# A change to a kernel

A Trainium2 kernel in raw Bass. Each change is traced through the code before it is run; then its result is given, and at the end why.

## The kernel

This version passes the check below. Parts that the changes do not touch are left out, as marked.

~~~python
import concourse.bass as bass
from concourse import mybir
from contextlib import ExitStack
fp32 = mybir.dt.float32
bf16 = mybir.dt.bfloat16
i32 = mybir.dt.int32
u32 = mybir.dt.uint32
ALU = mybir.AluOpType
ACT = mybir.ActivationFunctionType
AX = mybir.AxisListType
def gps_layer(nc, x, src_col, src_row, edge_attr, u_in, W1, b1, W2, b2, WqkvT, bqkv, WprojT, bproj, temperature,
              routerT, ew1, eb1, ew2, eb2, out):
    N, C = x.shape
    P = 125
    T = N // P
    EA = edge_attr.shape[1]
    ET = src_col.shape[1]
    CH = 16
# ... lines 19 to 23 left out
    SR = 16
    OR = 32
    PRE = 4
    XC = 5
# ... lines 28 to 30 left out
    H = temperature.shape[0]
    D = C // H
    E = ew1.shape[0]
    OFF = 16
    QC = OFF * D // 128
    LF = 16 + D + 1
    VE = D + 1
    VW = 64
# ... lines 39 to 45 stand in the diff
    NBK = (T - 1) // BPB + 1
    BANK = 512
    LN_EPS = 1e-5
    EPS2 = 1e-24
    SC = float(D) ** 0.25
# ... lines 51 to 53 left out
    with ctx:
        def sb(name, shape, dt=fp32):
            return ctx.enter_context(nc.sbuf_tensor(name, shape, dt))
        def sem(name):
            return ctx.enter_context(nc.semaphore(name))
        tables = [nc.dram_tensor(f"edge_sums{k}", (TROWS, TW), fp32, kind="Internal").ap() for k in range(G4)]
        hpre_dram = nc.dram_tensor("hpre_rows", (T * 128, MC * P), fp32, kind="Internal").ap()
        routed = nc.dram_tensor("routed_rows", (E * REG + 128, XF), fp32, kind="Internal").ap()
        youts = nc.dram_tensor("expert_outputs", (2 * N, C), fp32, kind="Internal").ap()
        x_res = sb("x_res", [P, T, C])
# ... lines 64 to 70 left out
        edges = sb("edges", [128, 2, CH, F])
        same = sb("same", [128, SR, 128])
# ... lines 73 to 75 left out
        ones = sb("ones", [128, 128])
        ident = sb("ident", [128, 128])
        upper = sb("upper", [P, P])
# ... lines 79 to 94 left out
        sq_half = sb("sq_half", [128, 1])
        bias3 = sb("bias3", [3, NBR, C], bf16)
        ones3 = sb("ones3", [3, P], bf16)
# ... lines 98 to 110 stand in the diff
        r1_off = [0]
        def carve(shape, dt=fp32, parts=None, at=None):
            n = 1
            for s in shape[1:]:
                n *= s
            words = (n + 1) // 2 if dt == bf16 else n
            o = r1_off[0] if at is None else at
            if at is None:
                r1_off[0] += words
            assert o + words <= 16500, o + words
            v = r1[0:shape[0], o:o + words]
            if dt != fp32:
                v = v.bitcast(dt)
                if dt == bf16:
                    v = v[:, 0:n]
            if len(shape) == 3:
                v = v.rearrange("p (a b) -> p a b", a=shape[1])
            elif len(shape) == 4:
                v = v.rearrange("p (a b c) -> p a b c", a=shape[1], b=shape[2])
            elif len(shape) == 5:
                v = v.rearrange("p (a b c d) -> p a b c d", a=shape[1], b=shape[2], c=shape[3])
            return v
# ... lines 133 to 154 left out
        r2 = carve([P, 2, H])
        rr = carve([P, 2, H])
        rq = carve([P, 2, H])
# ... lines 158 to 194 stand in the diff
        e_end = carve([128, E])
        past = carve([128, NS, E])
        pasts = carve([128, NS, E])
# ... lines 198 to 200 left out
        xs = carve([128, SB, XF])
# ... lines 202 to 205 left out
        y_idx = carve([128, SB], u32)
        FT = 5
        rank8 = sb("rank8", [P, E])
# ... lines 209 to 220 left out
        def bank(b, parts=128, a=0, z=BANK):
            return ps[0:parts, b * BANK + a:b * BANK + z]
# ... lines 223 to 228 left out
        consts = sem("consts")
# ... lines 230 to 245 left out
        mean_ready = sem("mean_ready")
# ... lines 247 to 278 left out
        hpre_stored = [sem(f"hpre_stored{h}") for h in range(2)]
# ... lines 280 to 301 left out
        hpre_back = [sem(f"hpre_back{h}") for h in range(2)]
        ha_ps = sem("ha_ps")
        hsum_ready = sem("hsum_ready")
# ... lines 305 to 315 stand in the diff
        lg_ready = sem("lg_ready")
        sh_ready = sem("sh_ready")
        ex_ready = sem("ex_ready")
# ... lines 319 to 329 stand in the diff
        eh_ps = sem("eh_ps")
        hT_ready = sem("hT_ready")
        w1_copied = sem("w1_copied")
# ... lines 333 to 336 left out
        yb_loaded = [sem(f"yb_loaded{g}") for g in range(T // FT)]
# ... lines 338 to 341 left out
        def wait(eng, s, n):
            if not (isinstance(n, int) and n <= 0):
                eng.wait_ge(s, n)
        def hold(eng, s, n):
            if isinstance(n, int):
                wait(eng, s, n)
            else:
                eng.wait_ge(s, n)
                eng.sem_inc(gate)
        def tiles(body, behind, between=()):
            between = dict(between)
            for t in range(T + behind):
                if t in between:
                    between[t]()
                body(t, t % 2, t // 2)
# ... lines 357 to 378 left out
        def outputs_of(g):
            if g < 2:
                at_ = (srow[:, :, :].rearrange("p h c -> p (h c)").bitcast(fp32), sums[:, :, :].rearrange("p r f -> p (r f)"))[g]
# ... lines 382 to 403 left out
        def _(sp):
# ... lines 405 to 417 left out
            for k in range(G4):
                sp.dma_start(tables[k].rearrange("(p r) f -> p (r f)", p=128), zero_rows).then_inc(tables_zeroed[k], 16)
            xv = x.rearrange("(p t) c -> p t c", p=P)
            def load_x(c):
                for a, z in PARTS:
                    sp.dma_start(x_res[a:z, c * XC:(c + 1) * XC, :], xv[a:z, c * XC:(c + 1) * XC, :]).then_inc(x_loaded[c], 16)
            def load_late(dst, s, slow=False):
                sp.dma_start(dst, s, allow_slow_non_contiguous=slow).then_inc(w_loaded, 16)
            load_rows(1)
            load_edges(1)
            sp.wait_ge(bias_ready, 1)
            for m in range(3):
                sp.dma_start(bias3[m:m + 1, :, :], bparts[:, m, :]).then_inc(bias_spread, 16)
# ... lines 431 to 451 left out
            sp.wait_ge(same_ready, ET)
            sp.wait_ge(dedup_ps, NGR)
            for k in range(G4):
                sp.wait_ge(added[k], 16 * NGR)
                for a, z in PARTS:
                    sp.dma_start(table_sb(k)[a:z], tables[k][0:N, :].rearrange("(p t) f -> p t f", p=P)[a:z]).then_inc(tables_back[k], 16)
            hv = hpre_dram.rearrange("(t p) c -> t p c", p=128)
            def load_hpre(t, u, k):
                if not inside(t):
                    return
                wait(sp, hsum_ready, t - 1)
                sp.dma_start(hpre2[:, u, :], hv[bass.ds(t, 1), :, :].rearrange("a p c -> (a p) c")).then_inc(hpre_back[u], 16)
            sp.wait_ge(x1_ready, T)
            sp.wait_ge(hpre_stored[0], 16 * (T // 2 + 1))
            sp.wait_ge(hpre_stored[1], 16 * (T // 2))
            load_hpre(0, 0, 0)
            load_hpre(1, 1, 0)
            for k in range(KC):
# ... lines 470 to 485 stand in the diff
                    wait(sp, ys_ready, s - (SB - 1))
                    wait(sp, idx_ready, s - (SB - 1))
                    sp.dma_start(xs[:, h, :], routed[bass.ds(row, 128), :]).then_inc(xs_loaded[h], 16)
            steps(sp, load_steps, SB, 0)
            for h in range(SB):
                sp.wait_ge(ys_stored[h], 16 * ((NS - h + SB - 1) // SB))
            sp.wait_ge(ey_ps, NS)
            for g in range(T // FT):
                for a, z in PARTS:
                    sp.dma_start(outputs_of(g)[a:z, 0, :, :], youts[0:N, :]
                                 .rearrange("(p t) c -> p t c", p=P)[a:z, g * FT:(g + 1) * FT, :]).then_inc(yb_loaded[g], 16)
            for g in range(0, T // FT, 2):
                sp.wait_ge(yb_added, g + 1)
                for a, z in PARTS:
                    sp.dma_start(out.rearrange("(p t) c -> p t c", p=P)[a:z, g * FT:(g + 1) * FT, :],
                                 x_res[a:z, g * FT:(g + 1) * FT, :]).then_inc(stored, 16)
            sp.wait_ge(stored, 32 * (T // FT))
        @block.gpsimd
        def _(pool):
            n = [0]
            def iota(v, pattern, cm=0):
                pool.iota(v, pattern, base=0, channel_multiplier=cm,
                          allow_small_or_imprecise_dtypes=True).then_inc(consts, 1)
            pool.memset(edges[:, :, :, EA:F], 1.0).then_inc(edges_one, 1)
            pool.memset(zeros[:, :], 0.0).then_inc(consts, 1)
            pool.iota(spare_row[:, :], [[0, 1]], base=N, channel_multiplier=1,
                      allow_small_or_imprecise_dtypes=True).then_inc(consts, 1)
# ... lines 513 to 523 stand in the diff
            pool.iota(pad_rows[:, C + 1:XF], [[0, 1]], base=2 * N, channel_multiplier=1,
# ... lines 525 to 536 stand in the diff
            for lo, w in ((2 * LF - 1, SC2), (LF + 16, 1.0), (LF, SC4), (LF - 1, SC2), (16, 1.0)):
                pool.affine_select(out=mask[:, :], in_=mask[:, :], compare_op=ALU.is_ge, fill=w, base=-lo,
                                   pattern=[[0, 2 * VE]], channel_multiplier=1).then_inc(pool_step, 1)
                n[0] += 1
                pool.wait_ge(pool_step, n[0])
            pool.affine_select(out=mask[:, 0:VE], in_=mask[:, 0:VE], compare_op=ALU.is_ge, fill=0.0, base=LF - 1,
                               pattern=[[0, VE]], channel_multiplier=-1).then_inc(consts, 1)
            pool.affine_select(out=mask[:, VE:2 * VE], in_=mask[:, VE:2 * VE], compare_op=ALU.is_ge, fill=0.0, base=-LF,
                               pattern=[[0, VE]], channel_multiplier=1).then_inc(consts, 1)
# ... lines 546 to 553 left out
            pool.memset(vn[:, :, :, D:VE], 1.0 / N).then_inc(mix_init, 1)
            pool.memset(last[:, :, :, LF - 1:LF], 1.0).then_inc(mix_init, 1)
            pool.sem_inc(mix_init)
            for g in range(NGR):
# ... lines 558 to 560 left out
                for k in range(G4):
                    j = g * G4 + k
                    if g == 0:
                        pool.wait_ge(tables_zeroed[k], 16)
                    wait(pool, added[k], 16 * g)
                    pool.indirect_dma_start(out=tables[k], out_offset=bass.IndirectOffsetOnAxis(ap=addr[:, j:j + 1], axis=0),
# ... lines 567 to 590 stand in the diff
                    hold(pool, idx_ready, s + 1)
                    pool.indirect_dma_start(out=youts, out_offset=bass.IndirectOffsetOnAxis(ap=y_idx[:, h:h + 1], axis=0),
                                            in_=ys[:, h, :], in_offset=None, bounds_check=2 * N - 1, oob_is_err=False).then_inc(ys_stored[h], 16)
            steps(pool, scatter_outputs, SB, 0)
        @block.scalar
        def _(act):
# ... lines 597 to 604 left out
            xv = x.rearrange("(p t) c -> p t c", p=P)
# ... lines 606 to 608 left out
            def sums_copy(g):
# ... lines 610 to 613 left out
                act.activation(sums[:, r0:r0 + G4, 0:F], bank(b, 128, c0, c0 + G4 * F).rearrange("p (k f) -> p k f", k=G4),
                               ACT.Copy).then_inc(sums_ready, 1)
            def x_sums(c):
                act.wait_ge(x_loaded[c], 32)
                for t in range(c * XC, (c + 1) * XC):
                    act.activation(x_dev[:, t % XC, :], x_res[:, t, :], ACT.Copy, accum_out=x_sum[:, t:t + 1]).then_inc(x_stats, 1)
                act.wait_ge(x_stats, c * (2 * XC + 2) + XC)
                here = slice(c * XC, (c + 1) * XC)
                act.activation(neg_mean[:, here], x_sum[:, here], ACT.Copy, scale=-1.0 / C).then_inc(x_stats, 1)
            def x_squares(c):
                here = slice(c * XC, (c + 1) * XC)
# ... lines 625 to 629 left out
                act.activation(rstd[:, here], rstd[:, here], ACT.Copy, scale=1.0 / C, bias=LN_EPS).then_inc(x_stats, 1)
                act.wait_ge(x_stats, (c + 1) * (2 * XC + 2))
                act.activation(rstd[:, here], rstd[:, here], ACT.Sqrt).then_inc(std_ready, 1)
# ... lines 633 to 683 left out
            def q_root(t, u):
# ... lines 685 to 687 left out
                act.activation(rr[:, u, :], r2[:, u, :], ACT.Sqrt).then_inc(qroot_ready, 1)
            def attn_copy(t, u):
# ... lines 690 to 692 left out
                act.activation(attnT[:, u, :, :], bank(7, 128, 0, KC * P).rearrange("p (k c) -> p k c", k=KC),
                               ACT.Copy).then_inc(attnT_ready, 1)
            def pass2(t, u, k):
                if inside(t):
                    for j in range(NJ):
                        rows = 2 * LF if j == H else 128
                        if j < NJ - 1:
                            wait(act, grp_ps[j % 2], split(t, j))
                            wait(act, y_added, t * (H // 2 + 1) + max(j // 2 - 1, 0))
                            act.activation(phT[0:rows, j // 2 % 2 * 2 + j % 2, :], bank(1 + j % 2, rows, 0, QC * P),
                                           ACT.Copy).then_inc(grp_ready[j % 2], 1)
                        else:
                            wait(act, grp_ps[j % 2], split(t, j))
                            wait(act, hpre_stored[u], k * 16)
                            act.activation(hpre[:, u, :], bank(1 + j % 2, 128, 0, MC * P), ACT.Copy).then_inc(grp_ready[j % 2], 1)
                            hold(act, grp_ready[j % 2], split(t, j))
                            act.dma_start(hpre_dram[bass.ds(t * 128, 128), :], hpre[:, u, :]).then_inc(hpre_stored[u], 16)
# ... lines 710 to 722 left out
            tiles(pass2, 2)
            for b in range(NBK):
                nb = min(BPB, T - b * BPB) * P
                act.wait_ge(aggT_ps, b + 1)
                act.activation(aggT[0:EA, b * BPB * P:b * BPB * P + nb], bank((0, 7, 5, 6)[b % 4], EA, 0, nb),
                               ACT.Copy).then_inc(aggT_ready, 1)
            def relu(t, u):
                if not inside(t):
                    return
                wait(act, hsum_ready, t + 1)
                act.activation(hs[:, u, :], hs[:, u, :], ACT.Relu).then_inc(hs_ready, 1)
# ... lines 734 to 760 stand in the diff
                s, h, nth = st
                wait(act, xs_ps, s + 1)
                wait(act, eh_ps, s - 1)
                act.activation(xsT[:, h % 2, :], bank(h % 2, 128, 0, C), ACT.Copy).then_inc(xsT_ready, 1)
            def gelu(st):
# ... lines 766 to 770 left out
                for k in range(KC):
                    z = act.activation(hT[:, h % 2, k * 128:(k + 1) * 128], bank(2 + h % 2, 128, k * 128, (k + 1) * 128), ACT.Gelu,
                                       bias=step_bias[:, k, bass.ds(s, 1)])
# ... lines 774 to 780 left out
            act.wait_ge(table_ready, 1)
# ... lines 782 to 786 left out
            for g in range(T // FT):
                for a, z in PARTS:
                    act.dma_start(outputs_of(g)[a:z, 1, :, :], youts[N:2 * N, :]
                                 .rearrange("(p t) c -> p t c", p=P)[a:z, g * FT:(g + 1) * FT, :]).then_inc(yb_loaded[g], 16)
            for g in range(1, T // FT, 2):
                act.wait_ge(yb_added, g + 1)
                for a, z in PARTS:
                    act.dma_start(out.rearrange("(p t) c -> p t c", p=P)[a:z, g * FT:(g + 1) * FT, :],
                                 x_res[a:z, g * FT:(g + 1) * FT, :]).then_inc(stored, 16)
        @block.tensor
        def _(pe):
            mm = pe.matmul
            def dedup(g):
# ... lines 800 to 803 left out
                wait(pe, sums_ready, g - 1 if g < PRE else g)
                for k in range(G4):
                    j = g * G4 + k
# ... lines 807 to 813 stand in the diff
                dedup(g)
            pe.wait_ge(wqkv_loaded, 16)
            pe.wait_ge(bias_spread, 48)
            pe.wait_ge(ones_ready, 2)
            def xT_of(t, u):
# ... lines 819 to 823 left out
                for k in range(KC):
                    m = pe.transpose(bank(0, 128, k * P, (k + 1) * P), xn[:, u, k * 128:(k + 1) * 128], ident[0:P, 0:P])
# ... lines 826 to 991 left out
            pe.wait_ge(mean_ready, 1)
# ... lines 993 to 1007 left out
            def layer2(t, u):
# ... lines 1009 to 1011 left out
                wait(pe, x2_ready, t - 1)
                for m in range(MC):
                    z = mm(bank(3 + u, P, 0, C), lhsT=hs[:, u, m * P:(m + 1) * P], rhs=w2s[:, m, :], start=(m == 0),
                           stop=(m == MC - 1))
                z.then_inc(gnn_ps, 1)
            def tok_T(t, u):
                if not inside(t):
                    return
# ... lines 1020 to 1026 stand in the diff
                    return
                wait(pe, tokr_ready, t + 1)
                wait(pe, lg_ready, t)
                for k in range(KC):
                    m = mm(bank(6, P, 0, E), lhsT=tokr[:, u, k * P:(k + 1) * P], rhs=wr[:, k, :], start=(k == 0), stop=(k == KC - 1))
                m.then_inc(lg_ps, 1)
            def gnn(t, u, k):
                ha(t, u)
                layer2(t - 1, 1 - u)
                tok_T(t - 3, 1 - u)
# ... lines 1037 to 1049 stand in the diff
                if not some(st):
                    return
                s, h, nth = st
                wait(pe, xs_loaded[h], nth * 16 + 16)
                wait(pe, xsT_ready, s - 1)
                for k in range(KC):
                    m = pe.transpose(bank(h % 2, 128, k * 128, (k + 1) * 128), xs[:, h, k * 128:(k + 1) * 128], ident[:, :])
                m.then_inc(xs_ps, 1)
            def layer(dst, xt, w, bias_row, col):
                for k in range(KC):
                    mm(dst, lhsT=xt[:, k * 128:(k + 1) * 128], rhs=w[:, k, bass.ds(col, C)], start=(k == 0), stop=False)
                return mm(dst, lhsT=ones3w[:, :], rhs=bias3[:, bias_row:bias_row + E, :].rearrange("p e c -> p (e c)")[:, bass.ds(col, C)],
# ... lines 1062 to 1095 left out
        def _(v):
            n = [0]
            def link(ins):
                n[0] += 1
                ins.then_inc(dve_step, 1)
                v.wait_ge(dve_step, n[0])
# ... lines 1102 to 1108 stand in the diff
            def compare(g):
                if g >= NGR:
                    return
# ... lines 1112 to 1114 left out
                for j in range(g * G4, (g + 1) * G4):
                    v.scalar_tensor_tensor(same[:, j % SR, :], srow[:, h, j % CH * 128:(j % CH + 1) * 128], src_f[:, j:j + 1],
                                           below[:, :], ALU.is_equal, ALU.mult, accum_out=rank[:, j:j + 1]).then_inc(same_ready, 1)
                if (g + 1) * G4 % CH == 0:
                    here = slice(c * CH, (c + 1) * CH)
                    v.wait_ge(same_ready, (c + 1) * CH)
                    link(v.scalar_tensor_tensor(rank[:, here], rank[:, here], 1.0, src_off[:, here], ALU.is_equal, ALU.mult))
                    v.tensor_scalar(addr[:, here], rank[:, here], spare_row[:, 0:1], None, ALU.add).then_inc(addr_ready, 1)
# ... lines 1123 to 1131 left out
            def x_scales(c):
                v.wait_ge(std_ready, c + 1)
                here = slice(c * XC, (c + 1) * XC)
                v.reciprocal(rstd[:, here], rstd[:, here]).then_inc(rstd_ready, 1)
            x_scales(0)
            def xn_of(t, u):
# ... lines 1138 to 1141 left out
                v.tensor_scalar(xn[:, u, :], x_res[:, bass.ds(t, 1), :].rearrange("p a c -> p (a c)"),
                                neg_mean[:, bass.ds(t, 1)], rstd[:, bass.ds(t, 1)], ALU.add, ALU.mult).then_inc(xn_ready, 1)
            def heads(ap, w):
                return ap.rearrange("p (h d) -> p h d", h=H) if w is None else ap.unsqueeze(2).to_broadcast([P, H, w])
            def keys(t, u):
# ... lines 1147 to 1150 left out
                v.tensor_reduce(ssq[:, u, :], phi[:, u, :, 0, :], AX.X, ALU.add).then_inc(ssq_ready, 1)
                wait(v, ssq_ready, t + 1)
                link(v.tensor_scalar(nm[:, u, :], ssq[:, u, :], EPS2, 1.0 / SC2, ALU.max, ALU.mult))
                v.reciprocal(r2[:, u, :], nm[:, u, :]).then_inc(rk2_ready, 1)
# ... lines 1155 to 1157 left out
                v.tensor_tensor(vr[:, u, :, 0:VE], vn[:, u, :, 0:VE], heads(r2[:, u, :], VE), ALU.mult).then_inc(vr_ready, 1)
# ... lines 1159 to 1217 left out
            def x1(t, u):
# ... lines 1219 to 1221 left out
                xv = x_res[:, bass.ds(t, 1), :].rearrange("p a c -> p (a c)")
# ... lines 1223 to 1267 left out
            v.tensor_tensor(ml.rearrange("p g (a e) -> p g a e", a=2)[:, :, :, 0:VE],
                            bank(3, 2 * LF, 0, H * VE).rearrange("p (g a e) -> p g a e", g=H // 2, a=2),
                            mask[:, :].rearrange("p (a e) -> p a e", a=2).unsqueeze(1).to_broadcast([2 * LF, H // 2, 2, VE]),
                            ALU.mult).then_inc(m_ready, 1)
# ... lines 1272 to 1277 left out
            v.tensor_tensor(w1a[EA:EA + 1, :], ps[EA:EA + 1, 7 * BANK:7 * BANK + HID], w1a[EA:EA + 1, :], ALU.add).then_inc(brow_read, 1)
# ... lines 1279 to 1281 left out
            for k in range(1, G4):
                v.wait_ge(tables_back[k], 32)
                link(v.tensor_tensor(acc[:, :, 0:F], acc[:, :, 0:F], table_sb(k)[:, :, 0:F], ALU.add))
            link(v.tensor_scalar(cmax, acc[:, :, EA], 1.0, None, ALU.max))
            link(v.reciprocal(cinv, cmax))
            v.tensor_tensor(acc[:, :, 0:EA], acc[:, :, 0:EA], cinv.unsqueeze(2).to_broadcast([P, T, EA]), ALU.mult).then_inc(mean_ready, 1)
            def hsum(t, u, k):
# ... lines 1289 to 1292 left out
                wait(v, gnn_ps, t - 1)
                v.tensor_tensor(hs[:, u, :], bank(1 + u, 128, 0, MC * P), hpre2[:, u, :], ALU.add).then_inc(hsum_ready, 1)
            def x2_of(t, u):
# ... lines 1296 to 1319 stand in the diff
                hold(v, lg_ps, t + 1)
                v.tensor_copy(lg[:, bass.ds(t, 1), :].rearrange("p a c -> p (a c)"), bank(6, P, 0, E)).then_inc(lg_ready, 1)
            def gnn(t, u, k):
                hsum(t, u, k)
                x2_of(t - 1, 1 - u)
                xl_of(t - 2, u)
# ... lines 1326 to 1409 stand in the diff
            link(v.tensor_tensor_scan(e_end, ones[:, 0:E], e_pad, 0.0, ALU.mult, ALU.add))
            link(v.tensor_tensor(past, step_row[:, :].unsqueeze(2).to_broadcast([128, NS, E]),
                                 e_end.unsqueeze(1).to_broadcast([128, NS, E]), ALU.is_ge))
            link(v.tensor_reduce(exp_f, past, AX.X, ALU.add))
            link(v.tensor_tensor(pasts, past, e_pad.unsqueeze(1).to_broadcast([128, NS, E]), ALU.mult))
            link(v.tensor_reduce(row_f, pasts, AX.X, ALU.add))
            link(v.tensor_tensor(row_f, step_row[:, :], row_f, ALU.subtract))
            link(v.scalar_tensor_tensor(row_f, exp_f, float(REG), row_f, ALU.mult, ALU.add))
            link(v.tensor_scalar(row_f, row_f, float(E * REG), None, ALU.min))
            link(v.tensor_copy(row_i[:, :], row_f[0:1, :]))
            link(v.tensor_tensor(pasts[:, :, 1:E], past[:, :, 0:E - 1], past[:, :, 1:E], ALU.subtract))
            link(v.tensor_scalar(pasts[:, :, 0:1], past[:, :, 0:1], -1.0, 1.0, ALU.mult, ALU.add))
            for k in range(KC):
                link(v.tensor_tensor(past, pasts, b1_cols[:, k, :].unsqueeze(1).to_broadcast([128, NS, E]), ALU.mult))
                link(v.tensor_reduce(step_bias[:, k, :], past, AX.X, ALU.add))
            link(v.tensor_scalar(exp_f, exp_f, float(E - 1), float(C), ALU.min, ALU.mult))
            v.tensor_copy(exp_i[:, :], exp_f[0:1, :]).then_inc(table_ready, 1)
            def w1_copy(st):
# ... lines 1428 to 1432 left out
                v.tensor_copy(w1_now[:, h % 2, :, :], ew1_s[:, :, bass.ds(col, C)]).then_inc(w1_copied, 1)
            def output_rows(st):
# ... lines 1435 to 1439 left out
                v.tensor_copy(y_idx[:, h:h + 1], xs[:, h, C + 1:XF]).then_inc(idx_ready, 1)
            def weigh(st):
# ... lines 1442 to 1446 left out
                v.tensor_scalar(ys[:, h, :], bank(6 + h % 2, 128, 0, C), xs[:, h, C:C + 1], None, ALU.mult).then_inc(ys_ready, 1)
# ... lines 1448 to 1451 left out
                    weigh(step_at(st, -1))
            v.wait_ge(table_ready, 1)
            v.wait_ge(ew_loaded, 16 * 2 * KC)
# ... lines 1455 to 1461 stand in the diff
                link(v.tensor_tensor(xv, xv, outputs_of(g)[:, 0, :, :], ALU.add))
                v.tensor_tensor(xv, xv, outputs_of(g)[:, 1, :, :], ALU.add).then_inc(yb_added, 1)
def kernel(**inputs):
# ... lines 1465 to 1491 left out
~~~

## The check

Each version is built for the chip and then run in the instruction-level simulator with its race detector on. The run must end, and the outputs must be finite and agree with the reference within bounds. A version can fail by a data race, a semaphore race, a deadlock, NaN or inf, wrong values, a read of memory that it has not written, or a refusal by the build. The simulator fills memory that was never written with NaN and refuses most reads of bytes that still belong to an earlier tile.

## Change 1, to the kernel above

~~~diff
--- before.py
+++ after.py
@@ -39,7 +39,7 @@
     SB = 6
     REG = N + 128
     NS = 2 * N // 128 + E
-    BATCHES = ((0, 8), (8, 16), (16, T))
+    BATCHES = ((0, 6), (6, 12), (12, 17), (17, 22), (22, T))
     XF = C + 2
     F = EA + 1
     BPB = 4
@@ -98,13 +98,12 @@
         ones3w = sb("ones3w", [3, 128], bf16)
         dst_row = sb("dst_row", [P, T])
         reg_start = sb("reg_start", [128, E])
-        reg_part = sb("reg_part", [128, E])
         step_row = sb("step_row", [128, NS])
         b1_cols = sb("b1_cols", [128, KC, E])
         step_bias = sb("step_bias", [128, KC, NS])
         pad_rows = sb("pad_rows", [128, XF])
-        pad_idx = sb("pad_idx", [128, E], u32)
-        row_idx = sb("row_idx", [P, 2, T], u32)
+        row_idx = sb("row_idx", [128, 2, T], u32)
+        pad_row = sb("pad_row", [1, E], i32)
         exp_i = sb("exp_i", [1, NS], i32)
         row_i = sb("row_i", [1, NS], i32)
         r1 = sb("r1", [128, 16500])
@@ -158,37 +157,35 @@
         rq2 = carve([P, 2, H])
         ry = carve([P, 2, H])
         r1_off[0] = 0
-        xl_all = carve([P, T, XF])
+        xl_all = carve([128, T, XF])
         hpre2 = carve([128, 2, MC * P])
         after_xl = r1_off[0]
         aggT = carve([EA + 1, T * P])
         cinv = carve([P, T])
         cmax = carve([P, T])
         hs = carve([128, 2, MC * P])
-        x2 = carve([P, 2, C])
-        xl = carve([P, 2, C])
         tokr = carve([128, 2, KC * P])
         st2 = carve([P, 2, 6])
         mv2 = carve([P, 2, 2])
         sd2 = carve([P, 2, 1])
+        eps_col = carve([P, 1])
         rs2 = carve([P, 2, 1])
         lg = carve([P, T, E])
-        pr = carve([P, T, E])
-        pw = carve([P, T, E])
-        eq = carve([P, T, E])
+        shifted = carve([P, T, E])
+        rest = carve([P, T, E])
         pick = carve([P, T, E])
-        slot = carve([P, T, E])
         most = max(t1 - t0 for t0, t1 in BATCHES)
-        tot_b = carve([128, E * most])
-        cumt_b = carve([128, E * most])
-        keeps = {n_: carve([128, E, n_]) for n_ in sorted({t1 - t0 for t0, t1 in BATCHES})}
-        carry = carve([128, E])
-        meta = carve([P, 2, T, 2])
-        first = carve([P, T, E])
-        second = carve([P, T, E])
-        both = carve([P, T, E])
-        top = carve([P, 2, T])
+        chosen = carve([P, 2, T, E])
+        both = carve([P, E * most])
+        upto = carve([P, E * most])
+        picked = carve([P, 2, most, E])
+        rows_f = carve([P, 2, most])
+        keeps = {n_: carve([P, E * n_]) for n_ in sorted({t1 - t0 for t0, t1 in BATCHES})}
+        carry = carve([P, E])
+        runner = carve([P, T])
         red = carve([P, T])
+        second_rows = (same[:, :, :].rearrange("p r c -> p (r c)"), edges[:, :, :, :].rearrange("p h c f -> p (h c f)"))
+        second_rows = [w[:, 0:most * XF].rearrange("p (t f) -> p t f", t=most) for w in second_rows]
         e_n = carve([128, E])
         e_i = carve([128, E], i32)
         e_pad = carve([128, E])
@@ -305,11 +302,9 @@
         hs_ready = sem("hs_ready")
         gnn_ps = sem("gnn_ps")
         x2_ready = sem("x2_ready")
-        ve2_ready = sem("ve2_ready")
+        var2_ready = sem("var2_ready")
         sd2_ready = sem("sd2_ready")
         xl_ready = sem("xl_ready")
-        xl_kept = sem("xl_kept")
-        res_ready = sem("res_ready")
         tok_ps = sem("tok_ps")
         tokr_ready = sem("tokr_ready")
         lg_ps = sem("lg_ps")
@@ -319,11 +314,18 @@
         mask_ready = sem("mask_ready")
         ranks_ps = sem("ranks_ps")
         meta_ready = sem("meta_ready")
-        meta_put = sem("meta_put")
+        rows_clear = sem("rows_clear")
+        idx_clear = sem("idx_clear")
+        second_kept = sem("second_kept")
+        pads_put = sem("pads_put")
+        residual = sem("residual")
+        table_ready = sem("table_ready")
+        routed_rows = [sem(f"routed_rows{c}") for c in range(2)]
+        spare_filled = sem("spare_filled")
         pads_ready = sem("pads_ready")
-        table_ready = sem("table_ready")
-        routed_rows = [sem(f"routed_rows{c}") for c in range(3)]
-        spare_filled = sem("spare_filled")
+        totals_ps = sem("totals_ps")
+        carry_ready = sem("carry_ready")
+        carried = sem("carried")
         xs_loaded = [sem(f"xs_loaded{h}") for h in range(SB)]
         xs_ps = sem("xs_ps")
         xsT_ready = sem("xsT_ready")
@@ -470,16 +472,21 @@
                 for dst, w in ((ew1_s, ew1), (ew2_s, ew2)):
                     sp.dma_start(dst[:, k, :].rearrange("p (e n) -> p e n", e=E),
                                  w.rearrange("e (k p) n -> k p e n", p=128)[k]).then_inc(ew_loaded, 16)
-            sp.wait_ge(consts, 20)
+            sp.wait_ge(consts, 19)
             sp.dma_start(routed[E * REG:E * REG + 128, :], pad_rows[:, :]).then_inc(spare_filled, 16)
             for t in (2, 3):
                 load_hpre(t, t % 2, 0)
             for t in range(4, T):
                 load_hpre(t, t % 2, 0)
+            sp.wait_ge(pads_ready, 1)
+            for e in range(E):
+                row = sp.value_load(pad_row[0:1, e:e + 1], min_val=0, max_val=E * REG - 128)
+                sp.dma_start(routed[bass.ds(row, 128), :], pad_rows[:, :]).then_inc(pads_put, 16)
             sp.wait_ge(table_ready, 1)
-            for c, count in ((0, T), (1, T), (2, E)):
-                sp.wait_ge(routed_rows[c], 16 * count)
+            for c in range(2):
+                sp.wait_ge(routed_rows[c], 16 * T)
             sp.wait_ge(spare_filled, 16)
+            sp.wait_ge(pads_put, 16 * E)
             def load_steps(sts):
                 for s, h, nth in filter(some, sts):
                     row = sp.value_load(row_i[0:1, bass.ds(s, 1)], min_val=0, max_val=E * REG)
@@ -513,11 +520,11 @@
             pool.memset(below[:, :], 1.0).then_inc(consts, 1)
             pool.memset(ones[:, :], 1.0).then_inc(consts, 1)
             pool.memset(ident[:, :], 0.0).then_inc(consts, 1)
-            pool.memset(upper[:, :], 0.0).then_inc(consts, 1)
-            iota(rank8[:, :], [[-1, E]])
+            pool.memset(upper[:, :], -1.0).then_inc(consts, 1)
+            pool.iota(rank8[:, :], [[-1, E]], base=E, channel_multiplier=0,
+                      allow_small_or_imprecise_dtypes=True).then_inc(consts, 1)
             iota(dst_row[:, :], [[1, T]], T)
             iota(reg_start[:, :], [[REG, E]])
-            iota(reg_part[:, :], [[0, E]], 1)
             iota(step_row[:, :], [[128, NS]])
             pool.memset(pad_rows[:, 0:C + 1], 0.0).then_inc(consts, 1)
             pool.memset(bias_more[:, :], 0.0).then_inc(bias_zeroed, 1)
@@ -525,12 +532,12 @@
                       allow_small_or_imprecise_dtypes=True).then_inc(consts, 1)
             pool.memset(mask[:, :], SC4).then_inc(consts, 1)
             pool.memset(sq_half[:, :], 1.0).then_inc(consts, 1)
-            pool.wait_ge(consts, 15)
+            pool.wait_ge(consts, 14)
             pool.affine_select(out=below[:, :], in_=below[:, :], compare_op=ALU.is_ge, fill=0.0, base=0,
                                pattern=[[-1, 128]], channel_multiplier=1).then_inc(below_ready, 1)
             pool.affine_select(out=ident[:, :], in_=ident[:, :], compare_op=ALU.not_equal, fill=1.0, base=0,
                                pattern=[[-1, 128]], channel_multiplier=1).then_inc(consts, 1)
-            pool.affine_select(out=upper[:, :], in_=upper[:, :], compare_op=ALU.is_ge, fill=1.0, base=0,
+            pool.affine_select(out=upper[:, :], in_=upper[:, :], compare_op=ALU.is_ge, fill=0.0, base=0,
                                pattern=[[-1, P]], channel_multiplier=1).then_inc(consts, 1)
             pool.affine_select(out=sq_half[:, :], in_=sq_half[:, :], compare_op=ALU.is_ge, fill=0.5, base=-D,
                                pattern=[[0, 1]], channel_multiplier=1).then_inc(consts, 1)
@@ -567,24 +574,25 @@
                                             in_=sums[:, j % OR, :], in_offset=None, compute_op=ALU.add).then_inc(added[k], 16)
             pool.wait_ge(x1_ready, T)
             pool.memset(aggT[EA:EA + 1, :], 1.0).then_inc(agg_one, 1)
+            pool.wait_ge(hpre_stored[0], 16 * (T // 2 + 1))
+            pool.wait_ge(hpre_stored[1], 16 * (T // 2))
+            pool.memset(xl_all[96:128, :, :], 0.0).then_inc(rows_clear, 1)
+            pool.wait_ge(mean_ready, 1)
+            for b in range(2):
+                pool.memset(second_rows[b][96:128, :, :], 0.0).then_inc(rows_clear, 1)
             for b, (t0, t1) in enumerate(BATCHES):
                 pool.wait_ge(meta_ready, b + 1)
-                pool.wait_ge(xl_kept, t1)
+                pool.wait_ge(second_kept, t1)
                 for c in range(2):
-                    if c == 1 and t1 == T:
-                        pool.wait_ge(pads_ready, 1)
-                        for e in range(E):
-                            pool.indirect_dma_start(out=routed,
-                                                    out_offset=bass.IndirectOffsetOnAxis(ap=pad_idx[:, e:e + 1], axis=0),
-                                                    in_=pad_rows[:, :], in_offset=None).then_inc(routed_rows[2], 16)
-                    if c == 1:
-                        pool.wait_ge(routed_rows[0], 16 * t1)
-                    pool.tensor_copy(xl_all[:, t0:t1, C:XF], meta[:, c, t0:t1, :]).then_inc(meta_put, 1)
-                    pool.wait_ge(meta_put, 2 * b + c + 1)
                     for t in range(t0, t1):
+                        rows = xl_all[:, t, :] if c == 0 else second_rows[b % 2][:, t - t0, :]
                         pool.indirect_dma_start(out=routed,
                                                 out_offset=bass.IndirectOffsetOnAxis(ap=row_idx[:, c, t:t + 1], axis=0),
-                                                in_=xl_all[:, t, :], in_offset=None).then_inc(routed_rows[c], 16)
+                                                in_=rows, in_offset=None, bounds_check=E * REG + 127,
+                                                oob_is_err=False).then_inc(routed_rows[c], 16)
+            for g in range(T // FT):
+                xv = x_res[:, g * FT:(g + 1) * FT, :]
+                pool.tensor_tensor(xv, xv, xl_all[0:P, g * FT:(g + 1) * FT, 0:C], ALU.add).then_inc(residual, 1)
             def scatter_outputs(sts):
                 for s, h, nth in filter(some, sts):
                     hold(pool, ys_ready, s + 1)
@@ -734,27 +742,31 @@
             def sd(t, u):
                 if not inside(t):
                     return
-                wait(act, ve2_ready, t + 1)
-                act.activation(sd2[:, u, :], sd2[:, u, :], ACT.Sqrt).then_inc(sd2_ready, 1)
+                wait(act, var2_ready, t + 1)
+                act.activation(sd2[:, u, :], mv2[:, u, 1:2], ACT.Sqrt, bias=eps_col[:, 0:1]).then_inc(sd2_ready, 1)
             def tok_copy(t, u):
                 if not inside(t):
                     return
                 wait(act, tok_ps, t + 1)
                 wait(act, lg_ps, t - 1)
                 act.activation(tokr[:, u, :], bank(5, 128, 0, KC * P), ACT.Copy).then_inc(tokr_ready, 1)
-                hold(act, xl_ready, t + 1)
-                act.activation(xl_all[:, bass.ds(t, 1), 0:C].rearrange("p a c -> p (a c)"), xl[:, u, :],
-                               ACT.Copy).then_inc(xl_kept, 1)
+                b = next(b for b, (t0, t1) in enumerate(BATCHES) if t < t1)
+                if t == 0:
+                    act.wait_ge(rows_clear, 3)
+                if t == BATCHES[b][0] and b >= 2:
+                    act.wait_ge(routed_rows[1], 16 * BATCHES[b - 2][1])
+                wait(act, xl_ready, t + 1)
+                act.activation(second_rows[b % 2][0:P, t - BATCHES[b][0], 0:C], xl_all[0:P, t, 0:C], ACT.Copy).then_inc(second_kept, 1)
             def gnn(t, u, k):
                 relu(t, u)
                 sd(t - 1, 1 - u)
                 tok_copy(t - 3, 1 - u)
             def exps(b):
                 t0, t1 = BATCHES[b]
-                act.wait_ge(sh_ready, b + 1)
-                act.activation(pr[:, t0:t1, :], pr[:, t0:t1, :], ACT.Exp).then_inc(ex_ready, 1)
-            tiles(gnn, 4, ((12, lambda: exps(0)), (20, lambda: exps(1))))
-            exps(2)
+                act.wait_ge(sh_ready, 2 * b + 2)
+                act.activation(runner[:, t0:t1], runner[:, t0:t1], ACT.Exp).then_inc(ex_ready, 1)
+            tiles(gnn, 4, [(t1 + 6, lambda b=b: exps(b)) for b, (t0, t1) in enumerate(BATCHES[:-1])])
+            exps(len(BATCHES) - 1)
             def xsT_copy(st):
                 if not some(st):
                     return
@@ -807,7 +819,7 @@
                     m = mm(bank(b, 128, c0 + k * F, c0 + (k + 1) * F), lhsT=same[:, j % SR, :], rhs=edges[:, h, j % CH, :],
                            start=True, stop=True)
                 m.then_inc(dedup_ps, 1)
-            pe.wait_ge(consts, 20)
+            pe.wait_ge(consts, 19)
             for b in (3, 4, 5, 6, 7):
                 mm(bank(b), lhsT=zeros[:, 0:128], rhs=zeros[:, 0:1].to_broadcast([128, BANK]), start=True, stop=False, skip_group_check=True)
             for g in range(PRE):
@@ -1020,7 +1032,7 @@
                 wait(pe, xl_ready, t + 1)
                 wait(pe, tokr_ready, t)
                 for k in range(KC):
-                    m = pe.transpose(bank(5, 128, k * P, (k + 1) * P), xl[:, u, k * 128:(k + 1) * 128], ident[0:P, 0:P])
+                    m = pe.transpose(bank(5, 128, k * P, (k + 1) * P), xl_all[0:P, t, k * 128:(k + 1) * 128], ident[0:P, 0:P])
                 m.then_inc(tok_ps, 1)
             def router(t, u):
                 if not inside(t):
@@ -1037,13 +1049,17 @@
                 router(t - 4, u)
             def ranks(b):
                 t0, t1 = BATCHES[b]
+                n_ = t1 - t0
                 pe.wait_ge(mask_ready, b + 1)
-                mm(bank(0, P, 0, (t1 - t0) * E), lhsT=upper[:, :], rhs=both[:, t0:t1, :].rearrange("p t e -> p (t e)"),
-                   start=True, stop=True)
-                mm(bank(7, 128, 0, (t1 - t0) * E), lhsT=ones[0:P, :], rhs=both[:, t0:t1, :].rearrange("p t e -> p (t e)"),
-                   start=True, stop=True).then_inc(ranks_ps, 1)
-            tiles(gnn, 4, ((18, lambda: ranks(0)), (24, lambda: ranks(1))))
-            ranks(2)
+                here = bank(0, P, 0, n_ * E)
+                mm(here, lhsT=upper[:, :], rhs=both[:, 0:E * n_].rearrange("p (e t) -> p t e", e=E), start=True, stop=False)
+                mm(here, lhsT=ones[0:P, 0:P], rhs=upto[:, 0:E * n_].rearrange("p (e t) -> p t e", e=E), start=False, stop=False)
+                mm(here, lhsT=ones[0:P, 0:P], rhs=carry.unsqueeze(1).to_broadcast([P, n_, E]), start=False, stop=True
+                   ).then_inc(ranks_ps, 1)
+            tiles(gnn, 4, [(t1 + 6, lambda b=b: ranks(b)) for b, (t0, t1) in enumerate(BATCHES[:-1])])
+            ranks(len(BATCHES) - 1)
+            pe.wait_ge(carry_ready, 1)
+            mm(bank(7, 128, 0, E), lhsT=ones[0:P, :], rhs=carry, start=True, stop=True).then_inc(totals_ps, 1)
             pe.wait_ge(table_ready, 1)
             pe.wait_ge(ew_loaded, 16 * 2 * KC)
             def xs_T(st):
@@ -1102,7 +1118,7 @@
             v.memset(zero_rows, 0.0).then_inc(zero_ready, 1)
             v.memset(sums[:, :, F:TW], 0.0).then_inc(sums_zeroed, 1)
             v.wait_ge(src_loaded, 16)
-            v.wait_ge(consts, 15)
+            v.wait_ge(consts, 14)
             link(v.tensor_copy(src_f[:, :], src_i))
             link(v.tensor_scalar(src_off[:, :], src_f[:, :], spare_row[:, 0:1], None, ALU.subtract))
             v.wait_ge(below_ready, 1)
@@ -1296,24 +1312,19 @@
                 if not inside(t):
                     return
                 wait(v, gnn_ps, t + 1)
-                wait(v, res_ready, t - 1)
-                v.tensor_tensor(x2[:, u, :], bank(3 + u, P, 0, C), x_res[:, bass.ds(t, 1), :].rearrange("p a c -> p (a c)"),
-                                ALU.add).then_inc(x2_ready, 1)
+                v.tensor_tensor(x_res[:, t, :], bank(3 + u, P, 0, C), x_res[:, t, :], ALU.add).then_inc(x2_ready, 1)
                 wait(v, x2_ready, t + 1)
-                link(v.bn_stats(st2[:, u, :], x2[:, u, :]))
-                link(v.bn_aggr(mv2[:, u, :], st2[:, u, :]))
-                v.tensor_scalar(sd2[:, u, :], mv2[:, u, 1:2], LN_EPS, None, ALU.add).then_inc(ve2_ready, 1)
+                link(v.bn_stats(st2[:, u, :], x_res[:, t, :]))
+                wait(v, sd2_ready, t - 1)
+                v.bn_aggr(mv2[:, u, :], st2[:, u, :]).then_inc(var2_ready, 1)
             def xl_of(t, u):
                 if not inside(t):
                     return
                 wait(v, sd2_ready, t + 1)
+                if t == 0:
+                    v.wait_ge(rows_clear, 1)
                 link(v.reciprocal(rs2[:, u, :], sd2[:, u, :]))
-                wait(v, tok_ps, t - 1)
-                wait(v, xl_kept, t - 1)
-                v.tensor_scalar(xl[:, u, :], x2[:, u, :], mv2[:, u, 0:1], rs2[:, u, :], ALU.subtract, ALU.mult).then_inc(xl_ready, 1)
-                wait(v, xl_ready, t + 1)
-                v.tensor_tensor(x_res[:, bass.ds(t, 1), :].rearrange("p a c -> p (a c)"), x2[:, u, :], xl[:, u, :],
-                                ALU.add).then_inc(res_ready, 1)
+                v.tensor_scalar(xl_all[0:P, t, 0:C], x_res[:, t, :], mv2[:, u, 0:1], rs2[:, u, :], ALU.subtract, ALU.mult).then_inc(xl_ready, 1)
             def lg_of(t, u):
                 if not inside(t):
                     return
@@ -1326,84 +1337,81 @@
                 lg_of(t - 4, u)
             def wide(a):
                 return a.unsqueeze(2).to_broadcast([P, a.shape[1], E])
-            def choose(b):
-                soften(b)
-                pick_one(b, 0)
-                pick_one(b, 1)
-                weights(b)
-            def soften(b):
+            def lead(b):
                 t0, t1 = BATCHES[b]
                 n_ = t1 - t0
-                p_, w_, k_, r_ = pr[:, t0:t1, :], pw[:, 0:n_, :], pick[:, 0:n_, :], red[:, 0:n_]
+                r_, z_, k_ = red[:, 0:n_], shifted[:, 0:n_, :], pick[:, 0:n_, :]
                 v.wait_ge(lg_ready, t1)
                 link(v.tensor_reduce(r_, lg[:, t0:t1, :], AX.X, ALU.max))
-                v.tensor_tensor(p_, lg[:, t0:t1, :], wide(r_), ALU.subtract).then_inc(sh_ready, 1)
-                v.wait_ge(ex_ready, b + 1)
-                link(v.tensor_reduce(r_, p_, AX.X, ALU.add))
-                link(v.reciprocal(r_, r_))
-                link(v.tensor_tensor(p_, p_, wide(r_), ALU.mult))
-            def pick_one(b, m):
+                link(v.tensor_tensor(z_, lg[:, t0:t1, :], wide(r_), ALU.subtract))
+                first_of(z_, k_, r_, chosen[:, 0, t0:t1, :], n_)
+            def first_of(z_, k_, r_, out_, n_):
+                link(v.scalar_tensor_tensor(k_, z_, 0.0, rank8[:, :].unsqueeze(1).to_broadcast([P, n_, E]),
+                                            ALU.is_equal, ALU.mult))
+                link(v.tensor_reduce(r_, k_, AX.X, ALU.max))
+                link(v.tensor_tensor(out_, k_, wide(r_), ALU.is_equal))
+            def follow(b):
                 t0, t1 = BATCHES[b]
                 n_ = t1 - t0
-                p_, w_, k_, r_ = pr[:, t0:t1, :], pw[:, 0:n_, :], pick[:, 0:n_, :], red[:, 0:n_]
-                best = top[:, m, t0:t1]
-                eq = (first, second)[m][:, t0:t1, :]
-                at_ = (p_, w_)[m]
-                link(v.tensor_reduce(best, at_, AX.X, ALU.max))
-                link(v.tensor_tensor(eq, at_, wide(best), ALU.is_equal))
-                link(v.scalar_tensor_tensor(k_, rank8[:, :].unsqueeze(1).to_broadcast([P, n_, E]), float(E), eq,
-                                            ALU.add, ALU.mult))
-                link(v.tensor_reduce(r_, k_, AX.X, ALU.max))
-                link(v.tensor_tensor(eq, k_, wide(r_), ALU.is_equal))
-                if m == 0:
-                    link(v.scalar_tensor_tensor(w_, eq, -2.0, p_, ALU.mult, ALU.add))
-                else:
-                    v.tensor_tensor(both[:, t0:t1, :], first[:, t0:t1, :], eq, ALU.add).then_inc(mask_ready, 1)
+                r_, z_, w_, k_ = red[:, 0:n_], shifted[:, 0:n_, :], rest[:, 0:n_, :], pick[:, 0:n_, :]
+                one, two = chosen[:, 0, t0:t1, :], chosen[:, 1, t0:t1, :]
+                link(v.scalar_tensor_tensor(w_, one, -1e30, z_, ALU.mult, ALU.add))
+                v.tensor_reduce(runner[:, t0:t1], w_, AX.X, ALU.max).then_inc(sh_ready, 1)
+                v.wait_ge(sh_ready, 2 * b + 1)
+                link(v.tensor_tensor(w_, w_, wide(runner[:, t0:t1]), ALU.subtract))
+                v.sem_inc(sh_ready)
+                first_of(w_, k_, r_, two, n_)
+                link(v.tensor_tensor(both[:, 0:E * n_].rearrange("p (e t) -> p e t", e=E), one.rearrange("p t e -> p e t"), two.rearrange("p t e -> p e t"), ALU.add))
+                v.tensor_tensor_scan(upto[:, 0:E * n_], keeps[n_], both[:, 0:E * n_], 0.0, ALU.mult, ALU.add).then_inc(mask_ready, 1)
             def weights(b):
                 t0, t1 = BATCHES[b]
                 r_ = red[:, 0:t1 - t0]
-                link(v.tensor_tensor(r_, top[:, 0, t0:t1], top[:, 1, t0:t1], ALU.add))
-                link(v.tensor_scalar(r_, r_, 1e-12, None, ALU.max))
+                v.wait_ge(ex_ready, b + 1)
+                link(v.tensor_scalar(r_, runner[:, t0:t1], 1.0, 1e-12, ALU.add, ALU.max))
+                if b >= 2:
+                    v.wait_ge(routed_rows[1], 16 * BATCHES[b - 2][1])
+                twin = second_rows[b % 2][0:P, 0:t1 - t0, :]
                 link(v.reciprocal(r_, r_))
-                link(v.tensor_tensor(meta[:, :, t0:t1, 0], top[:, :, t0:t1], r_.unsqueeze(1).to_broadcast([P, 2, t1 - t0]),
-                                     ALU.mult))
+                v.tensor_copy(xl_all[0:P, t0:t1, C], r_)
+                v.tensor_copy(xl_all[0:P, t0:t1, C + 1], dst_row[:, t0:t1])
+                v.tensor_tensor(twin[:, :, C], runner[:, t0:t1], r_, ALU.mult)
+                v.tensor_scalar(twin[:, :, C + 1], dst_row[:, t0:t1], float(N), None, ALU.add)
             def place(b):
                 t0, t1 = BATCHES[b]
                 n_ = t1 - t0
-                keep = keeps[n_]
-                tot = tot_b[:, 0:E * n_].rearrange("p (e t) -> p e t", e=E)
-                cumt = cumt_b[:, 0:E * n_].rearrange("p (e t) -> p e t", e=E)
-                sl = slot[:, 0:n_, :]
+                pk = picked[:, :, 0:n_, :]
                 v.wait_ge(ranks_ps, b + 1)
-                link(v.tensor_copy(tot, bank(7, 128, 0, n_ * E).rearrange("p (t e) -> p e t", e=E)))
-                link(v.tensor_tensor_scan(cumt_b[:, 0:E * n_], keep.rearrange("p e t -> p (e t)"), tot_b[:, 0:E * n_],
-                                          0.0, ALU.mult, ALU.add))
-                link(v.tensor_tensor(sl, bank(0, P, 0, n_ * E).rearrange("p (t e) -> p t e", e=E),
-                                     cumt[0:P].rearrange("p e t -> p t e"), ALU.add))
-                link(v.tensor_tensor(sl, sl, tot[0:P].rearrange("p e t -> p t e"), ALU.subtract))
-                link(v.tensor_tensor(sl, sl, carry[0:P, :].unsqueeze(1).to_broadcast([P, n_, E]), ALU.add))
-                link(v.tensor_tensor(carry[:, :], carry[:, :], cumt[:, :, n_ - 1], ALU.add))
-                if t1 == T:
-                    link(v.tensor_tensor(e_n, reg_part[:, :], carry, ALU.add))
-                    v.tensor_copy(pad_idx[:, :], e_n).then_inc(pads_ready, 1)
-                for m in range(2):
-                    link(v.tensor_tensor(pick[:, 0:n_, :], sl, (first, second)[m][:, t0:t1, :], ALU.mult))
-                    link(v.tensor_reduce(red[:, 0:n_], pick[:, 0:n_, :], AX.X, ALU.add))
-                    link(v.tensor_copy(row_idx[:, m, t0:t1], red[:, 0:n_]))
-                v.sem_inc(meta_ready)
+                link(v.tensor_tensor(pk, bank(0, P, 0, n_ * E).rearrange("p (t e) -> p t e", e=E).unsqueeze(1)
+                                     .to_broadcast([P, 2, n_, E]), chosen[:, :, t0:t1, :], ALU.mult))
+                link(v.tensor_reduce(rows_f[:, :, 0:n_], pk, AX.X, ALU.add))
+                v.tensor_copy(row_idx[0:P, :, t0:t1], rows_f[:, :, 0:n_]).then_inc(meta_ready, 1)
+                v.wait_ge(meta_ready, b + 1)
+                v.tensor_tensor(carry, carry, upto[:, 0:E * n_].rearrange("p (e t) -> p e t", e=E)[:, :, n_ - 1], ALU.add).then_inc(carried, 1)
+                v.wait_ge(carried, b + 1)
+            link(v.memset(eps_col, LN_EPS))
             for keep in keeps.values():
                 link(v.memset(keep, 1.0))
-                link(v.memset(keep[:, :, 0:1], 0.0))
-            link(v.tensor_copy(carry, reg_start[:, :]))
-            link(v.tensor_copy(meta[:, 0, :, 1], dst_row[:, :]))
-            link(v.tensor_scalar(meta[:, 1, :, 1], dst_row[:, :], float(N), None, ALU.add))
-            tiles(gnn, 4, (
-                (12, lambda: soften(0)), (14, lambda: pick_one(0, 0)), (16, lambda: (pick_one(0, 1), weights(0))),
-                (18, lambda: place(0)), (20, lambda: soften(1)), (22, lambda: pick_one(1, 0)),
-                (23, lambda: (pick_one(1, 1), weights(1))), (25, lambda: place(1))))
-            choose(2)
-            place(2)
-            link(v.tensor_tensor(e_n, carry, reg_start[:, :], ALU.subtract))
+                link(v.memset(keep.rearrange("p (e t) -> p e t", e=E)[:, :, 0:1], 0.0))
+            link(v.tensor_scalar(carry, reg_start[0:P, :], ident[0:P, 0:1], None, ALU.mult))
+            v.memset(row_idx[:, :, :], 1 << 20).then_inc(idx_clear, 1)
+            v.wait_ge(idx_clear, 1)
+            between = []
+            for b, (t0, t1) in enumerate(BATCHES[:-1]):
+                between += [(t1 + 4, lead, b), (t1 + 5, follow, b), (t1 + 6, weights, b), (t1 + 7, place, b)]
+            def routing(at):
+                for when, part, b in between:
+                    if when == at:
+                        part(b)
+            tiles(gnn, 4, [(at, lambda at=at: routing(at)) for at in range(T + 4)])
+            last_b = len(BATCHES) - 1
+            lead(last_b)
+            follow(last_b)
+            weights(last_b)
+            place(last_b)
+            v.sem_inc(carry_ready)
+            v.wait_ge(totals_ps, 1)
+            v.tensor_copy(pad_row[:, :], bank(7, 1, 0, E)).then_inc(pads_ready, 1)
+            link(v.tensor_tensor(e_n, bank(7, 128, 0, E), reg_start[:, :], ALU.subtract))
             link(v.tensor_scalar(e_i, e_n, 127.0, None, ALU.add))
             link(v.tensor_scalar(e_i, e_i, -128, None, ALU.bitwise_and))
             link(v.tensor_copy(e_pad, e_i))
@@ -1455,7 +1463,7 @@
             w1_copy((0, 0, 0))
             w1_copy((1, 1, 0))
             steps(v, expert_steps, SB, 2)
-            v.wait_ge(res_ready, T)
+            v.wait_ge(residual, T // FT)
             for g in range(T // FT):
                 xv = x_res[:, g * FT:(g + 1) * FT, :]
                 v.wait_ge(yb_loaded[g], 64)
~~~

### Trace

1. The hunks, in the diff's order.
   - BATCHES goes from three parts to five: (0,6), (6,12), (12,17), (17,22), (22,T).
   - Buffers: reg_part and pad_idx go. row_idx grows to 128 partitions, and pad_row [1,E] is new.
   - Carves in r1: x2, xl, pr, pw, first, second, meta and others go. shifted, rest, chosen, both, upto, picked, rows_f, runner and eps_col come. second_rows overlays same and edges.
   - Semaphores: res_ready, xl_kept and meta_put go. rows_clear, second_kept, pads_put, residual, totals_ps, carry_ready and carried come.
   - SP: consts 19, pad rows stored through registers.
   - Pool: upper becomes -1/0, consts 14, tail memsets, scatters without meta copies, residual add.
   - ACT: Sqrt with a bias, second_rows copies, exps per batch.
   - PE: transpose from xl_all, three accumulating matmuls per batch in bank 0, totals in bank 7.
   - DVE: x2 in place, lead/follow/weights/place, and a new hook list. The wait before the final loop is on residual.

2. Consts. Before the Pool wait the increments come from zeros, spare_row, below, ones, ident, upper, rank8, dst_row, reg_start, step_row, two for pad_rows, mask and sq_half. That is 14. The affine selects on ident, upper and sq_half and the two on mask add 5, giving 19. The three edited waits agree.

3. Rank arithmetic. `upper` keeps -1 where p - j >= 0 and is 0 elsewhere, so the first matmul gives minus the count over p >= j in tile t. `upto` is the inclusive running count over t, restarted per expert by the zeros in keep, and ones sums it over partitions. Together they give earlier tiles plus p < j. `carry` starts as reg_start on partition 0 only, through `ident[0:P, 0:1]`, so its sum over partitions is the region start. The formula closes. One group with start only on its first matmul is also what the Trainium skill's PSUM page asks for.

4. Value of T. `hpre_stored[0], 16 * (T // 2 + 1)` and `hpre_stored[1], 16 * (T // 2)` count even and odd tiles, so T is odd. The chunks XC = 5 and FT = 5 cover every tile, so T is a multiple of 5. It also exceeds 22, so T is 25, 35 or more. With T = 35 the last batch would be 13 tiles wide, and `w[:, 0:most * XF]` must fit the 16*128 = 2048 words of `same`. At C = 256 that needs 13*258 = 3354 words. Batch sizes 6, 6, 5, 5, 3 and the older 8, 8, 9 both end naturally at 25. T = 25 is taken. The shape line itself is left out.

5. Hooks. `tiles` runs `for t in range(T + behind)`, here 0 to 28. ACT and PE place hooks at t1 + 6: 12, 18, 23, 28, all inside. DVE places lead, follow, weights and place at t1 + 4 to t1 + 7:
   - b=0: 10, 11, 12, 13.
   - b=1: 16, 17, 18, 19.
   - b=2: 21, 22, 23, 24.
   - b=3: 26, 27, 28, 29.
   
   Is 29 reached? The list passed is `[(at, lambda at=at: routing(at)) for at in range(T + 4)]`, whose last entry is 28. routing(29) is never called, whatever the omitted tail of tiles holds. After the loop only last_b = 4 is run: `lead(last_b)` to `place(last_b)`. So place(3) is never issued.

6. Consequence of the missing place(3). place(0), place(1) and place(2) each do `.then_inc(meta_ready, 1)` and then `v.wait_ge(meta_ready, b + 1)`, leaving the value at 3. place(4) waits `ranks_ps, 5`. PE issues ranks(0..3) inside the loop and ranks(4) after it, and mask_ready reaches 5 because follow(3) at 27 and follow(4) do run. The wait is met. The row_idx copy raises meta_ready to 4. Then DVE waits for meta_ready >= 5. The only printed increments of meta_ready are in place, so nobody supplies the fifth. DVE stops for ever; `carried` would be short in the same way.

7. Does another engine unblock it? Pool passes `meta_ready, b + 1` at 4 for batch 3 using rows of row_idx still holding 1 << 20, which the bounds check drops, and then waits for 5 as well. PE waits on carry_ready, SP on pads_ready, and likely ACT on table_ready. All follow the stuck DVE instruction. Every engine is waiting.

8. Could something fail earlier? The new wait in tok_copy: tile 12 runs on ACT at trip 15 and needs routed_rows[1] at 96, from batch 0. place(0) is at DVE trip 13, with ranks(0) and exps(0) at trip 12 and second_kept 6 from ACT trip 8. Tile 17 at trip 20 needs place(1) at 19; tile 22 at trip 25 needs place(2) at 24. No earlier cycle.

9. Races before the hang. follow(4) overwrites `both` and `upto` without place(3)'s ranks_ps wait. lead(4) waits `lg_ready, t1` = 25, which comes after the lg_ps of router(24). PE issues that router in trip 28, after ranks(3), and the Trainium skill's TensorE page states that matmuls complete in program order. So the reads are done. second_rows of batch 2 is reused only after routed_rows[1] reaches its count. The head of xl_all is written after `rows_clear, 1`, while the Pool memsets of same and edges wait for mean_ready. Whether table_sb overlays those buffers is left out and is not used here.

10. Space and operands. The two [P,2,C] carves and many T*E carves go, while chosen and the small per-batch buffers come, so r1 does not evidently grow. eps_col is set by a linked memset before the gnn loop, and ACT reads it only after var2_ready. pad_row is written before pads_ready. The memsets at partition 96 lie within 32 partitions. No refusal is visible in printed lines.

11. Weighing. The missed hook at 29 is certain on every schedule once T is 25: meta_ready ends at 4 against a wait for 5. The rank formula and the buffer reuse hold as far as printed. The forecast is a hang in the last place call on the Vector queue, with the other engines waiting behind it. The remaining doubt is the omitted shape of x.

Verdict before the run: it deadlocks (chance of passing: 6 in 100).

### Result

The version deadlocked.

~~~text
DeadlockException: Deadlock detected!
simulate(): machine quiescent with 12 timeline(s) still parked — deadlock:
  The program has branches, so an instruction said to be still to come may never run.
  Core 0: PL is stuck at I-2665 (EventSemaphore, just before kernel.py:589): meta_ready (Sem215) is 4 and must be >= 5. Everything found on this core that adds to it has run; DVE I-13632 (TensorCopy, kernel.py:1387) is the last in program order.
  Core 0: DVE is stuck at I-13634 (TensorTensor, kernel.py:1389): meta_ready (Sem215) is 4 and must be >= 5. Everything found on this core that adds to it has run; DVE I-13632 (TensorCopy, kernel.py:1387) is the last in program order.
  Core 0: SP is stuck at I-255 (TensorLoad, kernel.py:483): pads_ready (Sem225) is 0 and must be >= 1. DVE I-13638 (TensorCopy, kernel.py:1413) would add 1, but comes 2 instructions after I-13634, where DVE is stuck.
  Core 0: PE is stuck at I-10168 (Matmult, kernel.py:1062): carry_ready (Sem227) is 0 and must be >= 1. DVE I-13636 (EventSemaphore, just before kernel.py:1413) would add 1, but comes 1 instruction after I-13634, where DVE is stuck.
  Core 0: ACT is stuck at I-4743 (Activation, kernel.py:776): 
~~~

## Trying a fix

Steps 5 and 6 found this fault: `place(3)` is due at hook 29 and the loop ends at 28, so meta_ready (Sem215) is 4 where PL and DVE need 5. A repair must issue it after the loop but before `lead(last_b)`, because `follow(last_b)` overwrites `both` and `upto`.

~~~diff
--- before.py
+++ after.py
@@ -1404,4 +1404,5 @@
                         part(b)
             tiles(gnn, 4, [(at, lambda at=at: routing(at)) for at in range(T + 4)])
+            routing(T + 4)
             last_b = len(BATCHES) - 1
             lead(last_b)
~~~

With T = 25, `routing(T + 4)` runs exactly `place(3)`. Its ranks_ps wait for 4 is served by `ranks(3)` at PE hook 28, and meta_ready and carried then reach 5. Bank 0 is read before `ranks(4)`, since mask_ready 5 follows. The routed_rows waits stay ordered through the ACT waits at trips 15, 20 and 25. What remains is a fault that the hang hid, in the pad stores, the residual add or a left-out overlay. Chance of passing: 80 in 100.

The patched version passed the check.

The pass confirms that the hang is gone and that none of the hidden faults that the forecast allowed for showed in this check; it was not run on a chip. The patch cures the fault: the rows and totals of batch 3 are now placed. A direct `place(last_b - 1)` before `lead(last_b)` would do the same. The try's "must" is too strict. What the reason given requires is that `place(3)` come before `follow(last_b)`, so it could also stand between `lead(last_b)` and `follow(last_b)`, or at hook 28 after `weights(3)`, since PE issues `ranks(3)` at its own hook 28.

## Why change 1 failed

The rule that decides the case comes from the code: a hook keyed beyond the last trip of its loop is never emitted, so neither its work nor its increments exist. Before the change the largest key in the Vector list was 25, for `place(1)`, inside a loop that ends at trip 28.

A chip would hang as well (not run): the Trainium skill's page on debugging hangs lists unsatisfiable semaphore waits as a cause.

The trace in hindsight. The forecast of a hang was right. Steps 5 and 6 decided it, and they hold.

Step 2 is false in "The three edited waits agree": four are edited, 19 on SP, 14 on Pool, 19 on PE and 14 on DVE, and all four agree.

Step 7's "ACT on table_ready" does not hold: the message, though cut off before it names the semaphore, has ACT at an Activation, I-4743, by line count the xsT copy, whose first call stands before ACT's table_ready wait and waits for xs_ps. On xs_ps, too, ACT sits behind DVE.

Step 4 inferred T = 25 because the shape is left out, and its C = 256 is a guess. The hang supports T = 25: with T of 26 or more, the loop would have reached trip 29. The patched version passed with one added call and nothing else changed, which bears out the finding of step 8 that no earlier cycle stood in the way.

To carry over. When a change moves work into hooks keyed by loop trip, compare the largest key with the last trip the loop reaches, for each batch up to the one handled after the loop. Then compare the number of calls emitted with the semaphore counts that later calls wait for.
